# A change to a kernel

A Trainium2 kernel in Tile. Each change is traced through the code before it is run; then its result is given, and at the end why.

## The inputs

From the reference program:

~~~python
kernel_name = 'mk_macaron_d1_jaxref_r4_e87e2b'
~~~

The reference program's inputs, by name, type and shape:

~~~text
L0_attn_x: float32 [16, 512, 256]
L0_attn_Wq: float32 [256, 1024]
L0_attn_bq: float32 [1024]
L0_attn_Wkv: float32 [256, 2048]
L0_attn_bkv: float32 [2048]
L0_attn_Wo: float32 [1024, 256]
L0_attn_bo: float32 [256]
L0_ffn_slot_query: float32 [1, 16, 256]
L0_ffn_d_Wq: float32 [256, 256]
L0_ffn_d_Wk: float32 [256, 256]
L0_ffn_d_Wv: float32 [256, 256]
L0_ffn_d_Wo: float32 [256, 256]
L0_ffn_d_bq: float32 [256]
L0_ffn_d_bk: float32 [256]
L0_ffn_d_bv: float32 [256]
L0_ffn_d_bo: float32 [256]
L0_ffn_c_Wq: float32 [256, 256]
L0_ffn_c_Wk: float32 [256, 256]
L0_ffn_c_Wv: float32 [256, 256]
L0_ffn_c_Wo: float32 [256, 256]
L0_ffn_c_bq: float32 [256]
L0_ffn_c_bk: float32 [256]
L0_ffn_c_bv: float32 [256]
L0_ffn_c_bo: float32 [256]
L0_ffn_e_ln_g: float32 [16, 256]
L0_ffn_e_ln_b: float32 [16, 256]
L0_ffn_e_W1: float32 [16, 256, 1024]
L0_ffn_e_b1: float32 [16, 1024]
L0_ffn_e_Wg: float32 [16, 256, 1024]
L0_ffn_e_bg: float32 [16, 1024]
L0_ffn_e_W2: float32 [16, 1024, 256]
L0_ffn_e_b2: float32 [16, 256]
~~~

## The kernel

This version passes the check below.

~~~python
import math
from contextlib import ExitStack
import concourse.bass as bass
import concourse.tile as tile
from concourse import mybir
from concourse.masks import make_identity
from concourse._compat import with_exitstack
F32 = mybir.dt.float32
AF = mybir.ActivationFunctionType
ALU = mybir.AluOpType
AX = mybir.AxisListType
PSUM = bass.MemoryType.PSUM
P = 128
NB, S, D = 16, 512, 256
NT = S // P
NC = D // P
GB = 4
PB = 2
FH, DH = 16, 16
NS = 16
F = 1024
NF = F // P
NQ = 4
QW = F // NQ
NL = QW // P
R = P // NQ
EW = NC * F
EARLY, BUFS = 7, 11
AH, DQ = 16, 64
HG = 4
NHG = AH // HG
EPS = 1e-5
NEG = -1.0e30
BIG = 3.0e38
R_CBQ, R_CBK, R_CBV, R_B2, R_BQ, R_BK, R_BV, R_ALL = 0, 2, 4, 6, 38, 46, 54, 62
@with_exitstack
def macaron_kernel(ctx: ExitStack, tc: tile.TileContext, a: dict, out: bass.AP):
    nc = tc.nc
    ctx.enter_context(tc.manual_schedule(engines={mybir.EngineType.PE}))
    const = ctx.enter_context(tc.tile_pool(name="const", bufs=1))
    resident = ctx.enter_context(tc.tile_pool(name="resident", bufs=1))
    small = ctx.enter_context(tc.tile_pool(name="small", bufs=4))
    psum = ctx.enter_context(tc.tile_pool(name="psum", bufs=8, space=PSUM))
    def ps(name):
        return psum.tile([P, 512], F32, tag="b", name=name, bufs=8)
    def place(b, name):
        return resident.tile([P, NT * D], F32, tag=f"r{b}", name=f"{name}{b}")
    def by_token(t):
        return t.rearrange("p (t d) -> p t d", t=NT)
    def by_width(t):
        return t.rearrange("p (c s) -> p c s", c=NC)
    xin = a["attn_x"].rearrange("b (t p) d -> b p t d", p=P)
    xout = out.rearrange("b (t p) d -> b p t d", p=P)
    xs = [by_token(place(b, "x")) for b in range(NB)]
    def chunks(t, src, eng):
        eng.dma_start(t, src.rearrange("(c p) f -> p c f", p=P))
        return t
    ident = const.tile([P, P], F32, tag="ident", name="ident")
    make_identity(nc, ident)
    eps = const.tile([P, 1], F32, tag="eps", name="eps")
    nc.gpsimd.memset(eps, EPS)
    own = const.tile([P, P // DH], F32, tag="own", name="own")
    nc.gpsimd.memset(own, 1.0)
    nc.gpsimd.affine_select(out=own, in_=own, compare_op=ALU.is_ge, fill=0.0, base=0,
                            pattern=[[-DH, P // DH]], channel_multiplier=1)
    nc.gpsimd.affine_select(out=own, in_=own, compare_op=ALU.is_ge, fill=0.0, base=DH - 1,
                            pattern=[[DH, P // DH]], channel_multiplier=-1)
    dcol = const.tile([P, 3 * NC], F32, tag="dcol", name="dcol")
    qk = const.tile([P, NC, FH * NS], F32, tag="qk", name="qk")
    sbias = const.tile([P, NC], F32, tag="sbias", name="sbias")
    bcol = const.tile([P, R_ALL], F32, tag="bcol", name="bcol")
    b1g = const.tile([P, 2, NS, NF], F32, tag="b1g", name="b1g")
    with tc.tile_pool(name="setup", bufs=1) as su:
        for t in range(NT):
            nc.sync.dma_start(xs[0][:, t, :], xin[0][:, t, :])
        sq = su.tile([NS, D], F32, tag="sq", name="sq")
        nc.scalar.dma_start(sq, a["slot_query"][0])
        d_wq = chunks(su.tile([P, NC, D], F32, tag="d_wq", name="d_wq"), a["d_Wq"], nc.sync)
        d_wk = chunks(su.tile([P, NC, D], F32, tag="d_wk", name="d_wk"), a["d_Wk"], nc.sync)
        drow = su.tile([3 * NC, P], F32, tag="drow", name="drow")
        for r, nm in enumerate(("d_bq", "d_bk", "d_bv")):
            nc.scalar.dma_start(drow[r * NC:(r + 1) * NC, :], a[nm].rearrange("(c p) -> c p", p=P))
        for b in range(1, NB):
            nc.sync.dma_start(xs[b], xin[b])
        pt = ps("p_sqT")
        for c in range(NC):
            nc.tensor.transpose(pt[:, c * NS:(c + 1) * NS], sq[:, c * P:(c + 1) * P], ident[:NS, :NS])
        nc.tensor.transpose(pt[:, 2 * NS:2 * NS + 3 * NC], drow, ident[:3 * NC, :3 * NC])
        sqT = su.tile([P, NC, NS], F32, tag="sqT", name="sqT")
        nc.vector.tensor_copy(sqT.rearrange("p c q -> p (c q)"), pt[:, :NC * NS])
        nc.vector.tensor_copy(dcol, pt[:, 2 * NS:2 * NS + 3 * NC])
        d_wkT = su.tile([P, NC, D], F32, tag="d_wkT", name="d_wkT")
        pw = ps("p_wkT")
        for c in range(NC):
            for k in range(NC):
                nc.tensor.transpose(pw[:, c * D + k * P:c * D + (k + 1) * P], d_wk[:, k, c * P:(c + 1) * P], ident)
        nc.scalar.copy(d_wkT.rearrange("p c d -> p (c d)"), pw)
        qT = su.tile([P, NC, NS], F32, tag="qT", name="qT")
        qbd = su.tile([P, NC, P], F32, tag="qbd", name="qbd")
        pq = ps("p_q")
        for c in range(NC):
            for k in range(NC):
                nc.tensor.matmul(pq[:, c * NS:(c + 1) * NS], d_wq[:, k, c * P:(c + 1) * P], sqT[:, k, :],
                                 start=(k == 0), stop=(k == NC - 1))
            nc.vector.tensor_scalar(qT[:, c, :], pq[:, c * NS:(c + 1) * NS], dcol[:, c:c + 1],
                                    1.0 / math.sqrt(DH), ALU.add, ALU.mult)
            nc.vector.tensor_tensor(
                qbd[:, c, :].rearrange("p (h q) -> p h q", q=NS),
                qT[:, c, :].unsqueeze(1).to_broadcast([P, P // DH, NS]),
                own.unsqueeze(2).to_broadcast([P, P // DH, NS]), ALU.mult)
        pk = ps("p_qk")
        for k in range(NC):
            for c in range(NC):
                nc.tensor.matmul(pk[:, k * FH * NS + c * P:k * FH * NS + (c + 1) * P],
                                 d_wkT[:, c, k * P:(k + 1) * P], qbd[:, c, :], start=True, stop=True)
        nc.vector.tensor_copy(qk.rearrange("p k q -> p (k q)"), pk)
        pb = ps("p_sb")
        for c in range(NC):
            nc.tensor.matmul(pb[:, c:c + 1], qbd[:, c, :], dcol[:, NC + c:NC + c + 1], start=True, stop=True)
        nc.vector.tensor_copy(sbias, pb[:, :NC])
    causal = const.tile([P, S], F32, tag="causal", name="causal")
    nc.gpsimd.memset(causal, 0.0)
    nc.gpsimd.affine_select(out=causal, in_=causal, compare_op=ALU.is_ge, fill=NEG, base=S - P,
                            pattern=[[-1, S]], channel_multiplier=1)
    def more_constants(su):
        brow = su.tile([R_ALL, P], F32, tag="brow", name="brow", bufs=1)
        for r, nm in ((R_CBQ, "c_bq"), (R_CBK, "c_bk"), (R_CBV, "c_bv")):
            nc.sync.dma_start(brow[r:r + NC, :], a[nm].rearrange("(c p) -> c p", p=P))
        nc.sync.dma_start(brow[R_B2:R_B2 + NS * NC, :], a["e_b2"].rearrange("e (c p) -> (e c) p", p=P))
        for r, src in ((R_BQ, a["attn_bq"]), (R_BK, a["attn_bkv"][0:AH * DQ])):
            for u in range(2):
                nc.sync.dma_start(
                    brow[r + u * NHG:r + (u + 1) * NHG, :].rearrange("g (j i) -> g j i", j=HG),
                    src.rearrange("(g j u i) -> g u j i", g=NHG, j=HG, u=2)[:, u])
        nc.sync.dma_start(brow[R_BV:R_ALL, :], a["attn_bkv"][AH * DQ:].rearrange("(c p) -> c p", p=P))
        brs = []
        for k, nm in enumerate(("e_b1", "e_bg")):
            br = su.tile([NS * NQ, QW], F32, tag=f"br{k}", name=f"br{k}", bufs=1)
            nc.sync.dma_start(br, a[nm].rearrange("e (q i) -> (e q) i", q=NQ))
            brs.append(br)
        def pieces():
            pt = ps("p_bcol")
            nc.tensor.transpose(pt[:, :R_ALL], brow, ident[:R_ALL, :R_ALL])
            nc.vector.tensor_copy(bcol, pt[:, :R_ALL])
            pt = ps("p_b1g")
            n = NS * NQ
            for k, br in enumerate(brs):
                for l in range(NL):
                    i = k * NL + l
                    nc.tensor.transpose(pt[:, i * n:(i + 1) * n], br.rearrange("r (p l) -> r l p", l=NL)[:, l],
                                        ident[:n, :n])
                    nc.vector.tensor_copy(b1g[:, k].rearrange("p e (l q) -> p l e q", l=NL)[:, l],
                                          pt[:, i * n:(i + 1) * n].rearrange("p (e q) -> p e q", q=NQ))
        return pieces
    mvs, rstds = {}, {}
    def token_stats(b, t):
        g = b // PB
        if b % PB == 0 and t == 0:
            mvs[g] = small.tile([P, PB * NT, 2], F32, tag=f"mv{g}", name=f"mv{g}", bufs=2)
        st = small.tile([P, 6], F32, tag="bnst", name=f"bnst{b}_{t}")
        nc.vector.bn_stats(st, xs[b][:, t, :])
        nc.vector.bn_aggr(mvs[g][:, (b % PB) * NT + t, :], st)
    def inverse_std(dst, var, n, name):
        std = small.tile([P, n], F32, tag=f"std{n}", name=f"std_{name}")
        nc.scalar.activation(std, var, AF.Sqrt, bias=eps)
        nc.vector.reciprocal(dst, std)
    def pair_stats(g):
        for b in range(g * PB, (g + 1) * PB):
            for t in range(NT):
                token_stats(b, t)
    def pair_rstd(g, parts=1):
        rstds[g] = small.tile([P, PB * NT], F32, tag=f"rstd{g}", name=f"rstd{g}", bufs=1)
        n = PB * NT // parts
        for i in range(parts):
            inverse_std(rstds[g][:, i * n:(i + 1) * n], mvs[g][:, i * n:(i + 1) * n, 1], n, f"g{g}_{i}")
    def normalized(pool, b, bufs):
        h = pool.tile([P, NT, D], F32, tag="h", name=f"h{b}", bufs=bufs)
        for t in range(NT):
            i = (b % PB) * NT + t
            nc.vector.tensor_scalar(h[:, t, :], xs[b][:, t, :], mvs[b // PB][:, i, 0:1],
                                    rstds[b // PB][:, i:i + 1], ALU.subtract, ALU.mult)
        return h
    def width_first(h, b, hT, c):
        pt = ps(f"p_hT{b}_{c}")
        for t in range(NT):
            nc.tensor.transpose(pt[:, t * P:(t + 1) * P], h[:, t, c * P:(c + 1) * P], ident)
        if c == 0:
            nc.scalar.copy(hT[:, c, :], pt)
        else:
            nc.vector.tensor_copy(hT[:, c, :], pt)
    def ffn(n, last, ahead=None, then=None):
        with ExitStack() as es:
            fs = es.enter_context(tc.tile_pool(name=f"ffn{n}", bufs=1))
            kT = fs.tile([P, NC, NB, NS], F32, tag="kT", name="kT")
            vT = fs.tile([P, NC, NB, NS], F32, tag="vT", name="vT")
            c_wo = fs.tile([P, NC, D], F32, tag="c_wo", name="c_wo")
            cbo = fs.tile([P, D], F32, tag="cbo", name="cbo")
            hTs = {}
            with tc.tile_pool(name=f"early{n}", bufs=1) as ew, tc.tile_pool(name=f"slots{n}", bufs=1) as ss:
                w = {nm: ss.tile([P, NC, D], F32, tag=nm, name=nm) for nm in ("c_Wk", "c_Wv", "c_Wq", "d_Wo")}
                d_wv = ss.tile([P, NC, D], F32, tag="d_wv", name="d_wv")
                wvm = ss.tile([P, 2, NC, D], F32, tag="wvm", name="wvm")
                nc.scalar.dma_start(d_wv, a["d_Wv"].rearrange("(c p) f -> p c f", p=P))
                nc.gpsimd.memset(wvm, 0.0)
                for par in range(2):
                    for c in range(NC):
                        nc.gpsimd.tensor_copy(
                            wvm[:, par, c].rearrange("p (g two d) -> p g two d", two=2, d=DH)[:, :, par],
                            d_wv[:, c].rearrange("p (g two d) -> p g two d", two=2, d=DH)[:, :, par])
                rows = {}
                for nm, src in (("sqbo", a["slot_query"][0].unsqueeze(0).to_broadcast([P // NS, NS, D])),
                                ("dbo", a["d_bo"].partition_broadcast(P)),
                                ("ln_g", a["e_ln_g"].unsqueeze(0).to_broadcast([P // NS, NS, D])),
                                ("ln_b", a["e_ln_b"].unsqueeze(0).to_broadcast([P // NS, NS, D]))):
                    rows[nm] = ss.tile([P, D], F32, tag=nm, name=nm)
                    nc.sync.dma_start(rows[nm], src)
                for nm in w:
                    nc.sync.dma_start(w[nm], a[nm].rearrange("(c p) f -> p c f", p=P))
                nc.sync.dma_start(c_wo, a["c_Wo"].rearrange("(c p) f -> p c f", p=P))
                nc.sync.dma_start(cbo, a["c_bo"].partition_broadcast(P))
                nc.vector.tensor_scalar_mul(cbo, cbo, 0.5 / FH)
                nc.vector.tensor_tensor(rows["sqbo"], rows["sqbo"], rows["dbo"], ALU.add)
                load = Experts(ew)
                slots_and_experts(n, ss, load, w, wvm, rows, hTs, kT, vT)
            if ahead is not None:
                ahead()
            with tc.tile_pool(name=f"comb{n}", bufs=2) as cp:
                combine(n, cp, hTs, kT, vT, c_wo, cbo, last)
                if then is not None:
                    then()
    class Experts:
        def __init__(self, early):
            self.early, self.late, self.tiles, self.n = early, None, {}, 0
        def more(self, count=1):
            for _ in range(count):
                i, self.n = self.n, self.n + 1
                if i >= 3 * NS:
                    return
                e, k = divmod(i, 3)
                at = i if i < EARLY else i % BUFS
                pool = self.early if at < EARLY else self.late
                t = pool.tile([P, EW], F32, tag=f"w{at}", name=f"w{e}_{k}")
                src = a[("e_W1", "e_Wg", "e_W2")[k]][e]
                if k < 2:
                    nc.sync.dma_start(t, src.rearrange("(p c) f -> p (c f)", c=NC))
                    self.tiles[i] = t.rearrange("p (c f) -> p c f", c=NC)
                else:
                    nc.sync.dma_start(t.rearrange("p (q r) -> p q r", q=NQ),
                                      src.rearrange("(q p l) d -> p q (l d)", q=NQ, l=NL))
                    self.tiles[i] = t.rearrange("p (q l d) -> p q l d", q=NQ, l=NL)
        def of(self, e, k):
            while self.n <= 3 * e + k:
                self.more()
            return self.tiles[3 * e + k]
    def slots_and_experts(n, ss, load, w, wvm, rows, hTs, kT, vT):
        moT = ss.tile([P, NC, NB * NS], F32, tag="moT", name="moT")
        o = ss.tile([P, 2, D], F32, tag="o", name="o")
        oT = ss.tile([P, NC, NS, NB], F32, tag="oT", name="oT")
        hET = ss.tile([P, NC, NS + 1, NB], F32, tag="hET", name="hET")
        nc.gpsimd.memset(hET[:, :, NS, :], 0.0)
        def half_of_slots(m):
            po = ps(f"p_o{m}")
            for c in range(NC):
                nc.tensor.matmul(po[:, :D], moT[:, c, m * P:(m + 1) * P], w["d_Wo"][:, c, :],
                                 start=(c == 0), stop=(c == NC - 1))
            om = o[:, m, :]
            nc.vector.tensor_tensor(om, po[:, :D], rows["sqbo"], ALU.add)
            st = small.tile([P, 6], F32, tag="bnst", name=f"bnstE{m}")
            mv = small.tile([P, 2], F32, tag="mvE", name=f"mvE{m}")
            rs = small.tile([P, 1], F32, tag="rsE", name=f"rsE{m}")
            nc.vector.bn_stats(st, om)
            nc.vector.bn_aggr(mv, st)
            inverse_std(rs, mv[:, 1:2], 1, f"e{m}")
            hE = ss.tile([P, D], F32, tag="hE", name=f"hE{m}")
            nc.vector.tensor_scalar(hE, om, mv[:, 0:1], rs, ALU.subtract, ALU.mult)
            nc.vector.tensor_tensor(hE, hE, rows["ln_g"], ALU.mult)
            nc.vector.tensor_tensor(hE, hE, rows["ln_b"], ALU.add)
            def turned():
                pt = ps(f"p_oT{m}")
                for c in range(NC):
                    nc.tensor.transpose(pt[:, c * P:(c + 1) * P], om[:, c * P:(c + 1) * P], ident)
                for c in range(NC):
                    nc.tensor.transpose(pt[:, (NC + c) * P:(NC + c + 1) * P],
                                        hE.rearrange("p (i c) -> p c i", c=NC)[:, c], ident)
                nb = P // NS
                for c in range(NC):
                    nc.vector.tensor_copy(
                        hET[:, c, :NS, m * nb:(m + 1) * nb].rearrange("p e b -> p b e"),
                        pt[:, (NC + c) * P:(NC + c + 1) * P].rearrange("p (b e) -> p b e", e=NS))
                for c in range(NC):
                    b2 = bcol[:, R_B2:R_B2 + NS * NC].rearrange("p (e c) -> p c e", c=NC)[:, c]
                    nc.vector.tensor_tensor(
                        oT[:, c, :, m * nb:(m + 1) * nb].rearrange("p e b -> p b e"),
                        pt[:, c * P:(c + 1) * P].rearrange("p (b e) -> p b e", e=NS),
                        b2.unsqueeze(1).to_broadcast([P, nb, NS]), ALU.add)
            return turned
        def queries(b):
            pqs = []
            for c in range(NC):
                pq = ps(f"p_cq{b}_{c}")
                for k in range(NC):
                    nc.tensor.matmul(pq, w["c_Wq"][:, k, c * P:(c + 1) * P], hTs[b][:, k, :],
                                     start=(k == 0), stop=(k == NC - 1))
                pqs.append(pq)
            qT = by_width(place(b, f"cq{n}_"))
            for c in range(NC):
                bias = bcol[:, R_CBQ + c:R_CBQ + c + 1]
                if c == 0:
                    nc.scalar.activation(qT[:, c, :], pqs[c], AF.Identity, bias=bias)
                else:
                    nc.vector.tensor_scalar(qT[:, c, :], pqs[c], bias, 1.0, ALU.add, ALU.mult)
            hTs[b] = qT
        with tc.tile_pool(name=f"disp{n}", bufs=2) as dp:
            hs, ats, zT = {}, {}, None
            constants = more_constants(dp) if n == 0 else None
            tail = None
            load.more(EARLY)
            def norm(b):
                if b >= NB:
                    return
                if b % PB == 0:
                    pair_rstd(b // PB, PB if n == 0 and b == 0 else 1)
                hs[b] = normalized(dp, b, 4)
                if n == 0 and b % PB == 0 and b + PB < NB:
                    pair_stats(b // PB + 1)
            if n == 0:
                pair_stats(0)
            norm(0)
            norm(1)
            for i in range(NB + 2):
                if i < NB:
                    hTs[i] = by_width(place(i, f"hT{n}_"))
                    for c in range(NC):
                        width_first(hs[i], i, hTs[i], c)
                if i > 2:
                    atT = weights_transposed(dp, i - 2, ats.pop(i - 2))
                if 0 <= i - 1 < NB:
                    ats[i - 1] = slot_weights(dp, i - 1, hTs[i - 1])
                if i == 2:
                    atT = weights_transposed(dp, 0, ats.pop(0))
                if i == 5 and n == 0:
                    constants()
                if i > 0:
                    norm(i + 1)
                if i >= 2:
                    b = i - 2
                    if b % GB == 0:
                        if b > 0:
                            gathered(b // GB - 1, zT, moT, wvm)
                        zT = dp.tile([P, NC, FH, GB, NS], F32, tag="zT", name=f"zT{b}", bufs=1)
                    slot_sums(b, zT, hs.pop(b), atT)
                    if b == NB // 2:
                        tail = half_of_slots(0)
                    if b == NB // 2 + 1:
                        tail()
            queries(0)
            gathered(NB // GB - 1, zT, moT, wvm)
            queries(1)
            tail = half_of_slots(1)
        with tc.tile_pool(name=f"late{n}", bufs=1) as lw, tc.tile_pool(name=f"exp{n}", bufs=2) as ep:
            load.late = lw
            load.more(BUFS - EARLY)
            queries(2)
            queries(3)
            tail()
            experts(ep, load, w, hET, oT, kT, vT, [lambda b=b: queries(b) for b in range(4, NB)])
    def slot_weights(dp, b, hT):
        at = dp.tile([P, NC, S], F32, tag="at", name=f"at{b}")
        rsum = small.tile([P, NC], F32, tag="rsum", name=f"rsum{b}")
        mx = small.tile([P, NC], F32, tag="nmx", name=f"nmx{b}")
        for c in range(NC):
            psc = ps(f"p_ds{b}_{c}")
            for k in range(NC):
                nc.tensor.matmul(psc, qk[:, k, c * P:(c + 1) * P], hT[:, k, :], start=(k == 0), stop=(k == NC - 1))
            nc.vector.tensor_reduce(mx[:, c:c + 1], psc, AX.X, ALU.max)
            nc.gpsimd.tensor_tensor(mx[:, c:c + 1], mx[:, c:c + 1], sbias[:, c:c + 1], ALU.add)
            nc.gpsimd.tensor_tensor(mx[:, c:c + 1], sbias[:, c:c + 1], mx[:, c:c + 1], ALU.subtract)
            nc.scalar.activation(at[:, c, :], psc, AF.Exp, bias=mx[:, c:c + 1], accum_out=rsum[:, c:c + 1])
        rinv = small.tile([P, NC], F32, tag="rinv", name=f"rinv{b}")
        nc.vector.reciprocal(rinv, rsum)
        for c in range(NC):
            nc.gpsimd.tensor_scalar(at[:, c, :], at[:, c, :], rinv[:, c:c + 1], 1.0, ALU.mult, ALU.mult)
        return at
    def weights_transposed(dp, b, at):
        atT = dp.tile([P, NT, FH * NS], F32, tag="atT", name=f"atT{b}", bufs=1)
        for t0 in range(0, NT, 2):
            pt = ps(f"p_atT{b}_{t0}")
            for t in range(2):
                for c in range(NC):
                    nc.tensor.transpose(pt[:, t * 256 + c * P:t * 256 + (c + 1) * P],
                                        at[:, c, (t0 + t) * P:(t0 + t + 1) * P], ident)
            dst = atT[:, t0:t0 + 2, :].rearrange("p t q -> p (t q)")
            if t0 == 0:
                nc.scalar.copy(dst, pt)
            else:
                nc.vector.tensor_copy(dst, pt)
        return atT
    def slot_sums(b, zT, h, atT):
        pz = ps(f"p_z{b}")
        for c in range(NC):
            for t in range(NT):
                nc.tensor.matmul(pz[:, c * 256:(c + 1) * 256], h[:, t, c * P:(c + 1) * P], atT[:, t, :],
                                 start=(t == 0), stop=(t == NT - 1))
        nc.vector.tensor_copy(zT[:, :, :, b % GB, :], pz.rearrange("p (c h q) -> p c h q", c=NC, h=FH))
    def gathered(g, zT, moT, wvm):
        w = GB * NS
        pm = ps(f"p_mo{g}")
        for m in range(NC):
            for par in range(2):
                for c in range(NC):
                    for q in range(NQ):
                        h = m * (FH // 2) + q * 2 + par
                        nc.tensor.matmul(pm[q * R:(q + 1) * R, m * w:(m + 1) * w],
                                         wvm[:, par, c, m * P + q * R:m * P + (q + 1) * R],
                                         zT[:, c, h].rearrange("p b q -> p (b q)"),
                                         start=(par == 0 and c == 0), stop=(par == 1 and c == NC - 1))
        for m in range(NC):
            nc.vector.tensor_scalar(moT[:, m, g * w:(g + 1) * w], pm[:, m * w:(m + 1) * w],
                                    dcol[:, 2 * NC + m:2 * NC + m + 1], 1.0, ALU.add, ALU.mult)
    def experts(ep, load, w, hET, oT, kT, vT, fillers):
        o2T = ep.tile([P, NC, NS, NB], F32, tag="o2T", name="o2T", bufs=1)
        ugs = []
        for i in range(2):
            ug = ep.tile([P, NL, NQ, R], F32, tag=f"ug{i}", name=f"ug{i}", bufs=1)
            nc.gpsimd.memset(ug, 0.0)
            ugs.append(ug)
        pus, raws, ys = {}, {}, {}
        def hidden(e, k):
            if k == 0:
                pus[e] = ps(f"p_u{e}")
            wk = load.of(e, k)
            for c in range(NC):
                for q in range(NQ):
                    nc.tensor.matmul(pus[e][q * R:(q + 1) * R, k * QW:(k + 1) * QW],
                                     hET[:, c, e:e + 2, :].rearrange("p e b -> p (e b)"),
                                     wk[:, c, q * QW:(q + 1) * QW], start=(c == 0), stop=(c == NC - 1))
            if k == 1:
                raws[e] = ep.tile([P, 2, P, NL], F32, tag="raw", name=f"raw{e}")
                nc.scalar.copy(raws[e].rearrange("p k i l -> p (k i l)"), pus.pop(e))
        def gate(e):
            raw = raws.pop(e)
            pt = ps(f"p_raw{e}")
            for k in range(2):
                for l in range(NL):
                    i = k * NL + l
                    nc.tensor.transpose(pt[:, i * P:(i + 1) * P], raw[:, k, :, l], ident)
            u = ep.tile([P, 2, NF, NB], F32, tag="u", name=f"u{e}")
            nc.vector.tensor_tensor(u, pt.rearrange("p (k f r) -> p k f r", k=2, f=NF)[:, :, :, :NB],
                                    b1g[:, :, e, :].unsqueeze(3).to_broadcast([P, 2, NF, NB]), ALU.add)
            nc.scalar.activation(u, u, AF.Silu)
            nc.vector.tensor_tensor(ugs[e % 2].rearrange("p l q r -> p (l q) r")[:, :, :NB], u[:, 0], u[:, 1],
                                    ALU.mult)
        def back(e):
            w2 = load.of(e, 2)
            py = ps(f"p_y{e}")
            for l in range(NL):
                for q in range(NQ):
                    nc.tensor.matmul(py[q * R:(q + 1) * R, :D], ugs[e % 2][:, l, q, :], w2[:, q, l, :],
                                     start=(l == 0), stop=(l == NL - 1))
            ys[e] = ep.tile([P, D], F32, tag="y", name=f"y{e}")
            nc.scalar.copy(ys[e], py[:, :D])
        def onto_slots(e):
            y = ys.pop(e)
            pf = ps(f"p_f{e}")
            for c in range(NC):
                nc.tensor.transpose(pf[:, c * P:(c + 1) * P], y[:, c * P:(c + 1) * P], ident)
            to = o2T[:, :, e, :]
            nc.vector.tensor_reduce(to, pf[:, :NC * P].rearrange("p (c q r) -> p c r q", c=NC, q=NQ)[:, :, :NB, :],
                                    AX.X, ALU.add)
            nc.vector.tensor_tensor(to, to, oT[:, :, e, :], ALU.add)
        def keys_values(e0, ne):
            for dst, wm, r, s in ((kT, w["c_Wk"], R_CBK, 1.0 / math.sqrt(DH)), (vT, w["c_Wv"], R_CBV, 1.0)):
                pk = ps(f"p_kv{r}_{e0}")
                for c in range(NC):
                    at = pk[:, c * ne * NB:(c + 1) * ne * NB]
                    for k in range(NC):
                        nc.tensor.matmul(at, wm[:, k, c * P:(c + 1) * P],
                                         o2T[:, k, e0:e0 + ne].rearrange("p e b -> p (e b)"),
                                         start=(k == 0), stop=(k == NC - 1))
                    nc.vector.tensor_scalar(dst[:, c, :, e0:e0 + ne].rearrange("p b e -> p e b"),
                                            at.rearrange("p (e b) -> p e b", b=NB),
                                            bcol[:, r + c:r + c + 1], s, ALU.add, ALU.mult)
        for e in range(NS + 3):
            if e < NS:
                hidden(e, 0)
                hidden(e, 1)
            if 0 <= e - 2 < NS:
                back(e - 2)
            if 0 <= e - 1 < NS:
                gate(e - 1)
            if 0 <= e - 3 < NS:
                onto_slots(e - 3)
            if (2 <= e < 11 or e >= NS) and fillers:
                fillers.pop(0)()
            if 0 <= e - 3 < NS and (e - 3) % 4 == 3:
                keys_values(e - 6, 4)
            load.more(3)
        for one in fillers:
            one()
    def combine(n, cp, qTs, kT, vT, c_wo, cbo, last):
        xl, vws, ats, atTs, src = {}, {}, {}, {}, xout if n else xin
        def of_slots(b):
            bds = []
            for nm, t in (("kbd", kT), ("vbd", vT)):
                bd = cp.tile([P, NC, P], F32, tag=nm, name=f"{nm}{b}")
                nc.gpsimd.tensor_tensor(
                    bd.rearrange("p c (h e) -> p c h e", e=NS),
                    t[:, :, b, :].unsqueeze(2).to_broadcast([P, NC, P // DH, NS]),
                    own.unsqueeze(1).unsqueeze(3).to_broadcast([P, NC, P // DH, NS]), ALU.mult)
                bds.append(bd)
            return bds
        def values(b, vbd):
            vws[b] = cp.tile([P, NC, D], F32, tag="vw", name=f"vw{b}", bufs=4)
            pc = ps(f"p_vw{b}")
            for c in range(NC):
                nc.tensor.matmul(pc[:, c * D:(c + 1) * D], vbd[:, c, :], c_wo[:, c, :], start=True, stop=True)
            nc.vector.scalar_tensor_tensor(vws[b], pc.rearrange("p (c d) -> p c d", c=NC), 0.5,
                                           cbo.unsqueeze(1).to_broadcast([P, NC, D]), ALU.mult, ALU.add)
        def weigh(j, kbd):
            b, t0 = divmod(j, NT // 2)
            psc = ps(f"p_cs{j}")
            for t in range(2):
                tok = slice((2 * t0 + t) * P, (2 * t0 + t + 1) * P)
                for c in range(NC):
                    nc.tensor.matmul(psc[:, t * 256 + c * P:t * 256 + (c + 1) * P], qTs[b][:, c, tok], kbd[:, c, :],
                                     start=True, stop=True)
            sc = psc.rearrange("p (g e) -> p g e", e=NS)
            ng = 2 * FH
            mx = small.tile([P, ng], F32, tag="mx", name=f"mx{j}")
            nc.vector.tensor_reduce(mx, sc, AX.X, ALU.max)
            at = cp.tile([P, ng, NS], F32, tag="cat", name=f"cat{j}", bufs=5)
            nc.vector.tensor_tensor(at, sc, mx.unsqueeze(2).to_broadcast([P, ng, NS]), ALU.subtract)
            nc.scalar.activation(at, at, AF.Exp)
            sm = small.tile([P, ng], F32, tag="sm", name=f"sm{j}")
            nc.vector.tensor_reduce(sm, at, AX.X, ALU.add)
            nc.vector.reciprocal(sm, sm)
            nc.gpsimd.tensor_tensor(at, at, sm.unsqueeze(2).to_broadcast([P, ng, NS]), ALU.mult)
            ats[j] = at.rearrange("p g e -> p (g e)")
        def turned(j):
            at = ats.pop(j)
            atTs[j] = cp.tile([P, NC, 2 * P], F32, tag="catT", name=f"catT{j}")
            pt = ps(f"p_catT{j}")
            for c in range(NC):
                for t in range(2):
                    nc.tensor.transpose(pt[:, c * 256 + t * P:c * 256 + (t + 1) * P],
                                        at[:, t * 256 + c * P:t * 256 + (c + 1) * P], ident)
            nc.scalar.copy(atTs[j].rearrange("p c q -> p (c q)"), pt)
        def onto_tokens(j):
            b, t0 = divmod(j, NT // 2)
            atT = atTs.pop(j)
            py = ps(f"p_cy{j}")
            for t in range(2):
                for c in range(NC):
                    nc.tensor.matmul(py[:, t * D:(t + 1) * D], atT[:, c, t * P:(t + 1) * P], vws[b][:, c, :],
                                     start=(c == 0), stop=(c == NC - 1))
            if t0 == 0:
                xs[b] = by_token(place(b, f"x{n + 1}_"))
            xt = xs[b][:, 2 * t0:2 * t0 + 2, :]
            nc.vector.tensor_tensor(xt, py.rearrange("p (t d) -> p t d", t=2), xl[b][:, 2 * t0:2 * t0 + 2, :],
                                    ALU.add)
            if last:
                nc.sync.dma_start(xout[b][:, 2 * t0:2 * t0 + 2, :], xt)
        def fetch(b):
            if b < NB:
                xl[b] = cp.tile([P, NT, D], F32, tag="xl", name=f"xl{n}_{b}", bufs=4)
                nc.sync.dma_start(xl[b], src[b])
        nj = NB * NT // 2
        kbd, vbd = of_slots(0)
        for b in range(3):
            fetch(b)
        for j in range(nj + 4):
            b = j // 2
            if j < nj:
                weigh(j, kbd)
                if j % 2 == 0:
                    values(b, vbd)
                    if b + 1 < NB:
                        nxt = of_slots(b + 1)
                    fetch(b + 3)
                else:
                    kbd, vbd = nxt
            if 0 <= j - 3 < nj:
                turned(j - 3)
            if j >= 4:
                onto_tokens(j - 4)
    def attention_weights(aw):
        wq = aw.tile([P, NC, AH * DQ], F32, tag="wq", name="wq")
        wk = aw.tile([P, NC, AH * DQ], F32, tag="wk", name="wk")
        wv = aw.tile([P, NC, AH * DQ], F32, tag="wv", name="wv")
        wo = aw.tile([P, AH * DQ // P, D], F32, tag="wo", name="wo")
        cos = aw.tile([P, S], F32, tag="cos", name="cos")
        sin = aw.tile([P, S], F32, tag="sin", name="sin")
        for t, src in ((wq, a["attn_Wq"]), (wk, a["attn_Wkv"][:, 0:AH * DQ])):
            cols = src.rearrange("(c p) (g j u i) -> c g u p j i", p=P, g=NHG, j=HG, u=2)
            for hg in range(NHG):
                for c in range(NC):
                    for u in range(2):
                        at = (hg * 2 + u) * P
                        nc.sync.dma_start(t[:, c, at:at + P].rearrange("p (j i) -> p j i", j=HG),
                                          cols[c, hg, u])
        nc.sync.dma_start(wv, a["attn_Wkv"][:, AH * DQ:].rearrange("(c p) f -> p c f", p=P))
        nc.sync.dma_start(cos, a["cos"])
        nc.sync.dma_start(sin, a["sin"])
        nc.sync.dma_start(wo, a["attn_Wo"].rearrange("(c p) d -> p c d", p=P))
        row = aw.tile([P, D], F32, tag="row", name="row")
        nc.sync.dma_start(row, a["attn_bo"].partition_broadcast(P))
        return wq, wk, wv, wo, cos, sin, row
    def attention(wq, wk, wv, wo, cos, sin, row):
        with tc.tile_pool(name="att", bufs=2) as ap:
            hTs, hs = {}, {}
            def enter(b):
                if b % PB == 0 and b > 0:
                    pair_rstd(b // PB)
                if b % PB == PB - 1 and b + 1 < NB:
                    pair_stats((b + 1) // PB)
                hs[b] = normalized(ap, b, 1)
                for t in range(NT):
                    nc.gpsimd.tensor_tensor(xs[b][:, t, :], xs[b][:, t, :], row, ALU.add)
            def width(b):
                if b >= NB:
                    return []
                enter(b)
                hTs[b] = ap.tile([P, NC, S], F32, tag="hT", name=f"ahT{b}")
                return [lambda c=c: width_first(hs[b], b, hTs[b], c) for c in range(NC)]
            def rotated(b, hg, nm, w, r):
                prods = {}
                def half(u):
                    pq = ps(f"p_{nm}{b}_{hg}_{u}")
                    for k in range(NC):
                        nc.tensor.matmul(pq, w[:, k, (hg * 2 + u) * P:(hg * 2 + u + 1) * P], hTs[b][:, k, :],
                                         start=(k == 0), stop=(k == NC - 1))
                    bias = bcol[:, r + u * NHG + hg:r + u * NHG + hg + 1]
                    for i, tab in ((0, cos), (1, sin)) if u == 0 else ((2, sin), (3, cos)):
                        m = ap.tile([P, S], F32, tag=f"rope{i}", name=f"rope{nm}{b}_{hg}_{i}", bufs=2 - i // 2)
                        nc.vector.scalar_tensor_tensor(m, pq, bias, tab, ALU.add, ALU.mult)
                        prods[i] = m
                dst = ap.tile([P, HG // 2, S], F32, tag=f"{nm}T", name=f"{nm}T{b}_{hg}")
                def second():
                    half(1)
                    nc.gpsimd.tensor_tensor(prods[0], prods[0], prods[2], ALU.subtract)
                    nc.gpsimd.tensor_tensor(prods[1], prods[1], prods[3], ALU.add)
                    for j in range(HG):
                        for u in range(2):
                            p0 = (j % 2) * DQ + u * (DQ // 2)
                            nc.sync.dma_start(dst[p0:p0 + DQ // 2, j // 2, :],
                                              prods[u][j * 32:(j + 1) * 32, :])
                return dst, [lambda: half(0), second]
            def values(b, hg):
                v = ap.tile([P, NT, HG * DQ], F32, tag="v", name=f"v{b}_{hg}")
                def two(t0):
                    pv = ps(f"p_v{b}_{hg}_{t0}")
                    for t in range(2):
                        for k in range(NC):
                            nc.tensor.matmul(pv[:, t * 256:(t + 1) * 256],
                                             hTs[b][:, k, (t0 + t) * P:(t0 + t + 1) * P],
                                             wv[:, k, hg * HG * DQ:(hg + 1) * HG * DQ],
                                             start=(k == 0), stop=(k == NC - 1))
                    nc.scalar.copy(v[:, t0:t0 + 2, :].rearrange("p t d -> p (t d)"), pv)
                return v, [lambda: two(0), lambda: two(2)]
            qoff = [P * i * (i + 1) // 2 for i in range(NT + 1)]
            koff = [0]
            for i in range(NT):
                koff.append(koff[-1] + S - i * P)
            def weigh(b, hg, pair, qT, kT):
                nm = f"{b}_{hg}_{pair}"
                pr = [ap.tile([P, qoff[NT]], F32, tag="pr", name=f"pr{nm}_{j}", bufs=3) for j in range(2)]
                mn = small.tile([P, NT, 2], F32, tag="amn", name=f"amn{nm}")
                rs = small.tile([P, NT, 2], F32, tag="ars", name=f"ars{nm}")
                place, banks = {}, {}
                for i in reversed(range(NT)):
                    w = (i + 1) * P
                    for j in range(2):
                        if i > 0:
                            banks[i, j] = ps(f"p_as{nm}_{i}_{j}")
                        psc = banks[max(i, 1), j]
                        at = psc[:, 2 * P:3 * P] if i == 0 else psc[:, :w]
                        pp = slice(j * DQ, (j + 1) * DQ)
                        nc.tensor.matmul(at, qT[pp, pair, i * P:(i + 1) * P], kT[pp, pair, :w],
                                         start=True, stop=True)
                        place[i, j] = at
                for i in reversed(range(NT)):
                    w = (i + 1) * P
                    for j in range(2):
                        blk = pr[j][:, qoff[i]:qoff[i + 1]]
                        nc.vector.tensor_tensor_reduce(
                            out=blk, in0=place[i, j], in1=causal[:, S - w:], scale=-1.0 / math.sqrt(DQ),
                            scalar=BIG, op0=ALU.add, op1=ALU.min, accum_out=mn[:, i, j:j + 1])
                        nc.scalar.activation(blk, blk, AF.Exp, bias=mn[:, i, j:j + 1], scale=-1.0,
                                             accum_out=rs[:, i, j:j + 1])
                for i in reversed(range(NT)):
                    nc.vector.reciprocal(rs[:, i, :], rs[:, i, :])
                    for j in range(2):
                        blk = pr[j][:, qoff[i]:qoff[i + 1]]
                        nc.gpsimd.tensor_scalar(blk, blk, rs[:, i, j:j + 1], 1.0, ALU.mult, ALU.mult)
                return pr
            def turned(nm, pr):
                prT = [ap.tile([P, koff[NT]], F32, tag="prT", name=f"prT{nm}_{j}") for j in range(2)]
                def columns(j, ts):
                    pt = ps(f"p_prT{nm}_{j}_{ts[0]}")
                    at = 0
                    for t in ts:
                        for i in range(t, NT):
                            nc.tensor.transpose(pt[:, at:at + P], pr[j][:, qoff[i] + t * P:qoff[i] + (t + 1) * P],
                                                ident)
                            at += P
                    nc.scalar.copy(prT[j][:, koff[ts[0]]:koff[ts[0]] + at], pt[:, :at])
                return prT, [lambda j=j, ts=ts: columns(j, ts)
                             for ts in ((2, 3), (1,), (0,)) for j in range(2)]
            def sum_values(nm, hg, pair, prT, v, oT):
                po = ps(f"p_av{nm}")
                for t in range(NT):
                    for j in range(2):
                        hd = (pair * 2 + j) * DQ
                        nc.tensor.matmul(po[j * DQ:(j + 1) * DQ, t * P:], v[:, t, hd:hd + DQ],
                                         prT[j][:, koff[t]:koff[t + 1]], start=(t == 0), stop=(t == NT - 1))
                bias = bcol[:, R_BV + hg * (HG // 2) + pair:R_BV + hg * (HG // 2) + pair + 1]
                nc.vector.tensor_scalar(oT[:, pair, :], po, bias, 1.0, ALU.add, ALU.mult)
            def leave(b, hg, oT):
                def two(t0):
                    py = ps(f"p_ay{b}_{hg}_{t0}")
                    for t in range(2):
                        for pair in range(HG // 2):
                            nc.tensor.matmul(py[:, t * D:(t + 1) * D],
                                             oT[:, pair, (t0 + t) * P:(t0 + t + 1) * P],
                                             wo[:, hg * (HG // 2) + pair, :],
                                             start=(pair == 0), stop=(pair == HG // 2 - 1))
                    xt = xs[b][:, t0:t0 + 2, :]
                    nc.vector.tensor_tensor(xt, py.rearrange("p (t d) -> p t d", t=2), xt, ALU.add)
                    if hg == NHG - 1:
                        for t in range(2):
                            token_stats(b, t0 + t)
                        nc.sync.dma_start(xout[b][:, t0:t0 + 2, :], xt)
                return [lambda: two(0), lambda: two(2)]
            units = [(b, hg) for b in range(NB) for hg in range(NHG)]
            q, k, v, oT, prT, pr = {}, {}, {}, {}, {}, {}
            def pair_name(p):
                return "_".join(map(str, (*units[p // 2], p % 2)))
            def queries_keys(u):
                if u >= len(units):
                    return []
                b, hg = units[u]
                q[u], one = rotated(b, hg, "q", wq, R_BQ)
                k[u], two = rotated(b, hg, "k", wk, R_BK)
                return one + two
            def some_values(u):
                if u >= len(units):
                    return []
                v[u], pieces = values(*units[u])
                return pieces
            def scores(p):
                if p // 2 < len(units):
                    pr[p] = weigh(*units[p // 2], p % 2, q[p // 2], k[p // 2])
            def turn(p, work):
                pieces = []
                if p // 2 < len(units):
                    prT[p], pieces = turned(pair_name(p), pr.pop(p))
                order = work[:3] + pieces[:3] + work[3:4] + pieces[3:] + work[4:]
                for one in order:
                    one()
            for one in width(0) + queries_keys(0) + some_values(0) + queries_keys(1):
                one()
            scores(0)
            turn(0, [])
            for p in range(2 * len(units)):
                u, pair = divmod(p, 2)
                scores(p + 1)
                if pair == 0:
                    oT[u] = ap.tile([P, HG // 2, S], F32, tag="oT", name=f"aoT{u}")
                sum_values(pair_name(p), units[u][1], pair, prT.pop(p), v[u], oT[u])
                if pair == 0:
                    out_of = leave(*units[u - 1], oT.pop(u - 1)) if u else []
                    late = width(units[u + 2][0]) if u + 2 < len(units) and units[u + 2][1] == 0 else []
                    turn(p + 1, out_of + some_values(u + 1) + late)
                else:
                    turn(p + 1, queries_keys(u + 2))
            for one in leave(*units[-1], oT.pop(len(units) - 1)):
                one()
    with ExitStack() as es:
        held = []
        def ahead():
            held.extend(attention_weights(es.enter_context(tc.tile_pool(name="attw", bufs=1, side="right"))))
        def first_stats():
            pair_stats(0)
            pair_rstd(0)
        ffn(0, False, ahead, first_stats)
        attention(*held)
    ffn(1, True)
_INS = [
    "L0_attn_x", "L0_attn_Wq", "L0_attn_bq", "L0_attn_Wkv", "L0_attn_bkv", "L0_attn_Wo", "L0_attn_bo",
    "L0_ffn_slot_query", "L0_ffn_d_Wq", "L0_ffn_d_Wk", "L0_ffn_d_Wv", "L0_ffn_d_Wo", "L0_ffn_d_bq",
    "L0_ffn_d_bk", "L0_ffn_d_bv", "L0_ffn_d_bo", "L0_ffn_c_Wq", "L0_ffn_c_Wk", "L0_ffn_c_Wv", "L0_ffn_c_Wo",
    "L0_ffn_c_bq", "L0_ffn_c_bk", "L0_ffn_c_bv", "L0_ffn_c_bo", "L0_ffn_e_ln_g", "L0_ffn_e_ln_b",
    "L0_ffn_e_W1", "L0_ffn_e_b1", "L0_ffn_e_Wg", "L0_ffn_e_bg", "L0_ffn_e_W2", "L0_ffn_e_b2",
]
def _rotary_tables():
    import numpy as np
    inv = np.float32(1.0) / np.power(np.float32(10000.0), np.arange(0, DQ, 2, dtype=np.float32) / np.float32(DQ))
    ang = inv.astype(np.float32)[:, None] * np.arange(S, dtype=np.float32)[None, :]
    return {"cos": np.tile(np.cos(ang), (HG, 1)), "sin": np.tile(np.sin(ang), (HG, 1))}
def kernel(**inputs):
    import numpy as _np
    import concourse.bacc as _bacc
    import concourse.tile as _tile
    from concourse import mybir as _mybir
    from concourse.bass_utils import run_bass_kernel_spmd as _run
    nc = _bacc.Bacc("TRN2", target_bir_lowering=False, num_devices=1)
    arrays, args = {}, {}
    given = {n.removeprefix("L0_").removeprefix("ffn_"): inputs[n] for n in _INS} | _rotary_tables()
    for name, v in given.items():
        v = _np.ascontiguousarray(v)
        arrays[f"in_{name}_dram"] = v
        args[name] = nc.dram_tensor(f"in_{name}_dram", v.shape, _mybir.dt.from_np(v.dtype), kind="ExternalInput").ap()
    out = nc.dram_tensor("out_0_dram", (NB, S, D), F32, kind="ExternalOutput").ap()
    with _tile.TileContext(nc) as tc:
        macaron_kernel(tc, args, out)
    r = _run(nc, [arrays], core_ids=[0])
    return r.results[0]["out_0_dram"]
~~~

## The check

Each version is built for the chip and then run in the instruction-level simulator with its race detector on. The run must end, and the outputs must be finite and agree with the reference within bounds. A version can fail by a data race, a semaphore race, a deadlock, NaN or inf, wrong values, a read of memory that it has not written, or a refusal by the build. The simulator fills memory that was never written with NaN and refuses most reads of bytes that still belong to an earlier tile. Tile gives a tile its slot at its first write; tiles of one tag take their slots in the order in which the code first writes them, while other ready work may be reordered; a deadlock over slots is found when the kernel is built.

## Change 1, to the kernel above

~~~diff
--- before.py
+++ after.py
@@ -65,6 +65,8 @@
                             pattern=[[-DH, P // DH]], channel_multiplier=1)
     nc.gpsimd.affine_select(out=own, in_=own, compare_op=ALU.is_ge, fill=0.0, base=DH - 1,
                             pattern=[[DH, P // DH]], channel_multiplier=-1)
+    own4 = const.tile([P, P // DH // 2], F32, tag="own4", name="own4")
+    nc.vector.tensor_reduce(own4, own.rearrange("p (g h) -> p h g", g=2), AX.X, ALU.add)
     dcol = const.tile([P, 3 * NC], F32, tag="dcol", name="dcol")
     qk = const.tile([P, NC, FH * NS], F32, tag="qk", name="qk")
     sbias = const.tile([P, NC], F32, tag="sbias", name="sbias")
@@ -501,12 +503,13 @@
         xl, vws, ats, atTs, src = {}, {}, {}, {}, xout if n else xin
         def of_slots(b):
             bds = []
-            for nm, t in (("kbd", kT), ("vbd", vT)):
-                bd = cp.tile([P, NC, P], F32, tag=nm, name=f"{nm}{b}")
+            for nm, t, mask in (("kbd", kT, own4), ("vbd", vT, own)):
+                n = mask.shape[1]
+                bd = cp.tile([P, NC, n * NS], F32, tag=nm, name=f"{nm}{b}")
                 nc.gpsimd.tensor_tensor(
                     bd.rearrange("p c (h e) -> p c h e", e=NS),
-                    t[:, :, b, :].unsqueeze(2).to_broadcast([P, NC, P // DH, NS]),
-                    own.unsqueeze(1).unsqueeze(3).to_broadcast([P, NC, P // DH, NS]), ALU.mult)
+                    t[:, :, b, :].unsqueeze(2).to_broadcast([P, NC, n, NS]),
+                    mask.unsqueeze(1).unsqueeze(3).to_broadcast([P, NC, n, NS]), ALU.mult)
                 bds.append(bd)
             return bds
         def values(b, vbd):
@@ -516,28 +519,40 @@
                 nc.tensor.matmul(pc[:, c * D:(c + 1) * D], vbd[:, c, :], c_wo[:, c, :], start=True, stop=True)
             nc.vector.scalar_tensor_tensor(vws[b], pc.rearrange("p (c d) -> p c d", c=NC), 0.5,
                                            cbo.unsqueeze(1).to_broadcast([P, NC, D]), ALU.mult, ALU.add)
-        def weigh(j, kbd):
+        def weigh(b, kbd):
+            H4 = P // DH // 2
+            pss = [ps(f"p_cs{b}_{g}") for g in range(2)]
+            for t in range(NT):
+                for c in range(NC):
+                    for g in range(2):
+                        rows = slice(g * P // 2, (g + 1) * P // 2)
+                        at = (t * NC + c) * H4 * NS
+                        nc.tensor.matmul(pss[g][:, at:at + H4 * NS], qTs[b][rows, c, t * P:(t + 1) * P],
+                                         kbd[rows, c, :], start=True, stop=True)
+            ng = NT * NC * H4
+            at = cp.tile([P, NT * NC, 2, H4, NS], F32, tag="cat", name=f"cat{b}", bufs=4)
+            for g in range(2):
+                sc = pss[g].rearrange("p (g e) -> p g e", e=NS)
+                mx = small.tile([P, ng], F32, tag="mx", name=f"mx{b}_{g}")
+                nc.vector.tensor_reduce(mx, sc, AX.X, ALU.max)
+                nc.vector.tensor_tensor(
+                    at[:, :, g], pss[g].rearrange("p (x h e) -> p x h e", h=H4, e=NS),
+                    mx.rearrange("p (x h) -> p x h", h=H4).unsqueeze(3).to_broadcast([P, NT * NC, H4, NS]),
+                    ALU.subtract)
+            flat = at.rearrange("p x g h e -> p (x g h e)")
+            grouped = at.rearrange("p x g h e -> p (x g h) e")
+            nc.scalar.activation(flat, flat, AF.Exp)
+            sm = small.tile([P, 2 * ng], F32, tag="sm", name=f"sm{b}")
+            nc.vector.tensor_reduce(sm, grouped, AX.X, ALU.add)
+            nc.vector.reciprocal(sm, sm)
+            for i in range(2):
+                part = slice(i * ng, (i + 1) * ng)
+                nc.gpsimd.tensor_tensor(grouped[:, part], grouped[:, part],
+                                        sm[:, part].unsqueeze(2).to_broadcast([P, ng, NS]), ALU.mult)
+            ats[b] = flat
+        def turned(j):
             b, t0 = divmod(j, NT // 2)
-            psc = ps(f"p_cs{j}")
-            for t in range(2):
-                tok = slice((2 * t0 + t) * P, (2 * t0 + t + 1) * P)
-                for c in range(NC):
-                    nc.tensor.matmul(psc[:, t * 256 + c * P:t * 256 + (c + 1) * P], qTs[b][:, c, tok], kbd[:, c, :],
-                                     start=True, stop=True)
-            sc = psc.rearrange("p (g e) -> p g e", e=NS)
-            ng = 2 * FH
-            mx = small.tile([P, ng], F32, tag="mx", name=f"mx{j}")
-            nc.vector.tensor_reduce(mx, sc, AX.X, ALU.max)
-            at = cp.tile([P, ng, NS], F32, tag="cat", name=f"cat{j}", bufs=5)
-            nc.vector.tensor_tensor(at, sc, mx.unsqueeze(2).to_broadcast([P, ng, NS]), ALU.subtract)
-            nc.scalar.activation(at, at, AF.Exp)
-            sm = small.tile([P, ng], F32, tag="sm", name=f"sm{j}")
-            nc.vector.tensor_reduce(sm, at, AX.X, ALU.add)
-            nc.vector.reciprocal(sm, sm)
-            nc.gpsimd.tensor_tensor(at, at, sm.unsqueeze(2).to_broadcast([P, ng, NS]), ALU.mult)
-            ats[j] = at.rearrange("p g e -> p (g e)")
-        def turned(j):
-            at = ats.pop(j)
+            at = ats[b][:, t0 * 512:(t0 + 1) * 512]
             atTs[j] = cp.tile([P, NC, 2 * P], F32, tag="catT", name=f"catT{j}")
             pt = ps(f"p_catT{j}")
             for c in range(NC):
@@ -564,25 +579,23 @@
             if b < NB:
                 xl[b] = cp.tile([P, NT, D], F32, tag="xl", name=f"xl{n}_{b}", bufs=4)
                 nc.sync.dma_start(xl[b], src[b])
-        nj = NB * NT // 2
         kbd, vbd = of_slots(0)
         for b in range(3):
             fetch(b)
-        for j in range(nj + 4):
-            b = j // 2
-            if j < nj:
-                weigh(j, kbd)
-                if j % 2 == 0:
-                    values(b, vbd)
-                    if b + 1 < NB:
-                        nxt = of_slots(b + 1)
-                    fetch(b + 3)
-                else:
-                    kbd, vbd = nxt
-            if 0 <= j - 3 < nj:
-                turned(j - 3)
-            if j >= 4:
-                onto_tokens(j - 4)
+        for b in range(NB + 2):
+            if b < NB:
+                weigh(b, kbd)
+            if b >= 2:
+                turned(2 * b - 4)
+            if b < NB:
+                values(b, vbd)
+                if b + 1 < NB:
+                    kbd, vbd = of_slots(b + 1)
+                fetch(b + 3)
+            if b >= 2:
+                turned(2 * b - 3)
+                onto_tokens(2 * b - 4)
+                onto_tokens(2 * b - 3)
     def attention_weights(aw):
         wq = aw.tile([P, NC, AH * DQ], F32, tag="wq", name="wq")
         wk = aw.tile([P, NC, AH * DQ], F32, tag="wk", name="wk")
~~~

### Trace

1. The hunks.
- Hunk 1 adds const tile `own4` [128, 4], a VectorE `tensor_reduce` of `own` viewed `p (g h) -> p h g`.
- Hunk 2: `of_slots` masks `kbd` with `own4` ([128, 2, 64]); `vbd` keeps `own` ([128, 2, 128]); a local `n` is assigned.
- Hunk 3: `weigh` works per batch, with two PSUM tiles `pss` (tag "b"), K=64 matmuls on partition halves, "cat" [128, 8, 2, 4, 16] with bufs=4, "mx" [128, 32], "sm" [128, 64]. `turned` slices `ats[b]`.
- Hunk 4: the loop runs b = 0..17; it touches the lifetimes of tags "xl", "vw", "cat", "catT", "kbd", "vbd", `r{b}`.

2. `own4`. The two `affine_select` lines keep own[p, h] = 1 where p − 16h ≥ 0 and 15 + 16h − p ≥ 0, so h = p // 16. The sum over g gives own4[p, h] = own[p, h] + own[p, 4 + h]: p = 5 sets h = 0, p = 70 (head 4) sets h = 0, p = 127 (head 7) sets h = 3. So own4[p, h] = 1 for h = (p mod 64) // 16. It is a free-axis reduce, SBUF to SBUF, traced after both GpSimd writes, and all four columns are written.

3. Does `n = mask.shape[1]` damage the `n` of `combine`? The assignment makes `n` local to `of_slots`, and it is set before any use there. `src`, `fetch` and `onto_tokens` read the outer `n`. No harm.

4. Score matmuls. Half g takes rows 64g..64g+63 of chunk c for both operands. kbd[p, c, h·16 + e] = kT[p, c, b, e]·own4[p, h], so column (h, e) is the dot product over the 16 rows of head 8c + 4g + h. `at = (t * NC + c) * H4 * NS`: (0,0) gives 0, (0,1) 64, (2,1) 320, (3,1) 448, ending at 512. Each bank is written whole, 2 KiB. Both operands start at partition 0 or at 64, and the output starts at partition 0 with 128 partitions.

5. Do the two row tiles collide? The Trainium skill, PSUM — Partial Sum Buffer, states that TensorE writes from different row tiles of one tiling mode into one bank × 32-partition quadrant at the same time raise a collision. Row tile 0 writes only `pss[0]`, row tile 64 only `pss[1]`, both are live together, and each PSUM tile fills a bank. Every matmul has `start=True, stop=True`; the same page says a start clears bits and not data, and nothing accumulates here, so earlier columns survive.

6. Softmax layout. `mx` has ng = 4·2·4 = 32 groups ordered (x, h), matching both views of `pss[g]`. Each VectorE op has at most one PSUM input. `at[:, :, g]` has three free dims, and g = 0, 1 cover the tile before the Exp. `grouped` has 64 groups, `sm` 64 columns, `part` 0:32 and 32:64. The flat index is t·256 + c·128 + (4g + h)·16 + e, the old layout extended to four token tiles. `turned(j)` takes 512·t0 onward, so it holds tokens 2·t0 and 2·t0 + 1, as `onto_tokens` expects. The values match the old arithmetic.

7. Indices. b = 2 gives j = 0, 1 (batch 0); b = 9 gives j = 14, 15; b = 17 gives j = 30, 31 (batch 15). `weigh(b)` and `values(b)` both run before `kbd, vbd` is rebound, so both see batch b.

8. Small tags. "cat": cat b is written in trip b and last read in trip b + 2, three alive of 4. "vw": the same span, 4 slots. "catT": two written per trip, both read in that trip, pool bufs=2. "kbd" and "vbd": tile b + 1 is written after the readers of tile b − 1 are traced. PSUM: at most 2 + 1 + 2 + 2 = 7 tiles per trip, each read within it, of 8. None asks for more than it has.

9. Tag "xl", bufs=4. Write: `nc.sync.dma_start(xl[b], src[b])`. Last read: the add in `onto_tokens(2b + 1)`.
- Old code: xl0..2 came first, xl3 at j = 0, xl4 at j = 2, while xl0 was last read at j = 5. The slot was therefore already awaited ahead of its release, by three half-trips.
- New code: xl3 in trip 0, xl4 in trip 1, xl5 in trip 2 before `onto_tokens(0)`; xl0 is released at the end of trip 2. xl(k+4) is traced in trip k + 1 and needs the release at the end of trip k + 2.
Old, in batch units: xl(k+4) at j = 2k + 2, release of xl k at j = 2k + 5. The lag is of the same kind, so the question is whether a cycle forms.

10. What depends on xl(k+4)? The VectorE adds in `onto_tokens` for batch k + 4, in trip k + 6, and the later "xl" fetches, which take their slots after it. What does the release of xl k need? `py` from TensorE, `vws[k]`, catT, and the DMA of xl k. None depends on a later "xl" tile. TensorE, held by `manual_schedule`, never reads "xl"; it needs only PSUM slots, and `py` of batch k is freed by an add whose input is already loaded. Tile gives the slot at the first write and may reorder other ready work, so the fetch of xl4 simply stands until xl0 is released.

11. Is the sync queue a cycle? With `last`, the stores `xout[b]` share that queue. If fetch xl(k+4) sits ahead of the store of batch k, its slot waits for VectorE adds, and those adds do not wait for that store, since each writes its own `r{b}` slot. In ffn(1) the load of `xout[b]` feeds the add that feeds the store to `xout[b]`, so that pair is ordered by data. In ffn(0), `ahead()` DMAs go to a separate pool. No cycle appears.

12. Slot `r{b}`: the new x tile is first written in trip b + 2; the last read of `qTs[b]` is `weigh(b)` in trip b, earlier on TensorE. Both halves of the tile are written before `first_stats` reads them.

13. Space. "cat" grows from 5·2 KiB to 4·4 KiB (+6 KiB); "kbd" shrinks by 1 KiB; "sm" grows by 4·128 B. Bytes per partition in comb0:
- resident 65536
- attw 4·8192 + 2·2048 + 1024 = 37888
- fs 2048·3 + 1024 = 7168
- cp 1024 + 2048 + 8192 + 16384 + 4096 + 16384 = 48128
- const and small under 10 KiB
The total is about 165 KiB. The Trainium skill, SBUF — State Buffer, gives about 208 KiB usable. The dispatch phase gains only about 0.5 KiB from `own4` and "sm": resident 64, fs 7, early 56, slots about 24.3, disp 16 + 8 + 4 + 8 + 2.5, const and small about 10, near 200 KiB, more than 5 KiB below the limit.

14. Weighing. Masks, layouts and indices reproduce the old result, banks are separate per row tile, and space fits. The riskiest new access is the pair of K=64 matmuls, closed by `pss = [ps(...) for g in range(2)]`. Next is the early "xl" fetch, which stalls but has no path back to its own release. The forecast is a pass, with a slot deadlock at build as the leading residual risk.

Verdict before the run: it passes the check (chance of passing: 82 in 100).

### Result

The version was refused by the build.

~~~text
ValueError: Not enough space for pool "exp0" with 12 kb per partition, max_allocated=0 in MemoryType.SB. There was 11.6875 kb per partition left
  Pool allocated at kernel.py:362
  line 828, in kernel: macaron_kernel(tc, args, out)
~~~

## Trying a fix

The message refuses pool "exp0": it asks for 12 KiB per partition and 11.6875 KiB is left, 320 bytes too few. Its own tiles explain the 12 KiB: `o2T` 2, two `ug` 2, "raw" 4, "u" 2, "y" 2, none of them changed. What grew is the pools that stay open around it. "sm" went from 32 to 64 columns in `small`, whose bufs=4 makes that 512 bytes more, and `own4` adds 16 bytes, 32 with padding. Without these 544 bytes "exp0" had 224 spare. Step 13 treated the few bytes as covered by a rough total. The repair has to take at least 320 bytes out of the lasting pools. "sm" is used only in `combine`, so pool `cp`, opened after the expert pools close, can hold it with the same four slots. "mx" keeps its 128 bytes per slot.

~~~diff
--- before.py
+++ after.py
@@ -543,5 +543,5 @@
             grouped = at.rearrange("p x g h e -> p (x g h) e")
             nc.scalar.activation(flat, flat, AF.Exp)
-            sm = small.tile([P, 2 * ng], F32, tag="sm", name=f"sm{b}")
+            sm = cp.tile([P, 2 * ng], F32, tag="sm", name=f"sm{b}", bufs=4)
             nc.vector.tensor_reduce(sm, grouped, AX.X, ALU.add)
             nc.vector.reciprocal(sm, sm)
~~~

The lasting pools lose 1024 bytes, so "exp0" should see 12.6875 KiB for its 12. Outside `combine` every phase then stands 480 bytes below the passing kernel. `cp` grows by 1 KiB to 48 KiB, in a phase with about 165 KiB in use. Slot count and access order of "sm" stay the same. What the refusal may have hidden is a fault in the new loop, such as a slot deadlock over "xl", though its lifetimes show no cycle. Chance of passing: 88 in 100.

The patched version passed the check.

The run confirms that the space fits and that the new loop holds no fault the check reports; it was not run on a chip. The patch cures the fault and gives up nothing of the change. "The repair has to take at least 320 bytes out of the lasting pools" is false: room in any pool open beside "exp0", or in "exp0" itself, counts. Leaving "sm" in `small` with bufs=2 would free 512 bytes, untested.

## Why change 1 failed

A pool must fit beside all pools still open, as the message shows. The Trainium skill, SBUF — State Buffer, gives about 208 KiB usable. The fullest phase is the expert phase, where `late0` opens beside `early0` and `slots0`: about 200864 B are held before the expert tiles. Only a narrow margin protected these lines before the change. Moving "sm" to `cp` is a real cure.

On a chip. The build refuses this version, so no program exists and nothing reaches a chip.

The trace in hindsight. Step 13 went wrong. It found the growth ("about 0.5 KiB from `own4` and "sm"") but tested it only against comb0 and the dispatch phase: "near 200 KiB, more than 5 KiB below the limit". It assumed without checking that dispatch was the peak. The line `with tc.tile_pool(name=f"late{n}", bufs=1) as lw, tc.tile_pool(name=f"exp{n}", bufs=2) as ep` opens 32 + 12 = 44 KiB where `disp` held 38.5 KiB, with `early` and `slots` still open. No step visited that phase.

"slots about 24.3" is also false: the tiles add to 27776 B, 27.1 KiB, which puts dispatch near 202.7 KiB. Const and small come to about 10272 B, slightly over 10 KiB, so step 13's "under 10 KiB" is false too. Step 14's "space fits" rested on these figures.

The residual risk named, a slot deadlock on "xl", is not a fault: the patched version keeps the same loop and passed.

To carry over. When a change adds or enlarges a tag in a pool that stays open while other pools open and close, add up in bytes every phase of nested pools that it spans, including phases the diff does not touch, and test the growth against the fullest one.
